# A change to a kernel

A Trainium2 kernel in raw Bass. Each change is traced through the code before it is run; then its result is given, and at the end why.

## The inputs

From the reference program:

~~~python
kernel_name = 'mk_conv_seq_d1_conv_nchw1024_r2_447b41'
_drawn_inputs = setup_inputs
def setup_inputs(seed: int=0):
    np.random.seed(seed)
    _w = jnp.asarray
    def _rec_inputs():
        import jax
        import jax.numpy as jnp
        _gk = jax.random.key(seed)
        x = -4.65e-05 + 0.9999 * jax.random.normal(jax.random.fold_in(_gk, 1), (8, 512, 32, 48), jnp.float32)
        return x
    x = _rec_inputs()
    def _L0_conv_setup():
        import jax, jax.numpy as jnp
        import numpy as np
        EPS = 1e-12
        key = jax.random.key(seed)
        k1, k2, k3, k4 = jax.random.split(key, 4)
        B, C, H, W_sp = (8, 512, 32, 48)
        N = 40
        x = jax.random.normal(k1, (B, C, H, W_sp), dtype=jnp.float32)
        centroids = jax.random.normal(k2, (N, C), dtype=jnp.float32)
        W = jax.random.normal(k3, (C, C), dtype=jnp.float32) * 0.02
        b = jax.random.normal(k4, (C,), dtype=jnp.float32) * 0.02
        return {'x': x, 'centroids': centroids, 'W': W, 'b': b}
    _L0_conv_all = _L0_conv_setup()
    _L0_conv_in = {k: v for k, v in _L0_conv_all.items() if k in ('centroids', 'W', 'b')}
    del _L0_conv_all
    return {'x': x, 'L0_conv_centroids': _L0_conv_in['centroids'], 'L0_conv_W': _L0_conv_in['W'], 'L0_conv_b': _L0_conv_in['b']}
def setup_inputs(seed=0):
    import zlib
    import numpy as np
    out = dict(_drawn_inputs(seed))
    spreads = {}
    factors = {}
    for name, (base, spread) in spreads.items():
        noise = np.random.default_rng([zlib.crc32(name.encode()), seed]).standard_normal(out[name].shape)
        drawn = base * np.exp(spread * noise) if base else spread * noise
        out[name] = jnp.asarray(drawn.astype(out[name].dtype))
    for name, factor in factors.items():
        out[name] = (out[name] * factor).astype(out[name].dtype)
    return out
~~~

## The kernel

This version passes the check below. Lines that stand in the diff are not repeated here, as marked.

~~~python
from contextlib import ExitStack
import numpy as np
import concourse.bass as bass
from concourse import mybir
F32 = mybir.dt.float32
F32R = mybir.dt.float32r
BF16 = mybir.dt.bfloat16
ALU = mybir.AluOpType
ACT = mybir.ActivationFunctionType
AXIS_X = mybir.AxisListType.X
P = 128
BATCH, C, HW, N = 8, 512, 32 * 48, 40
KC = C // P
UNIT = 512
PARTS = HW // UNIT
UNITS = BATCH * PARTS
TILES = UNIT // P
Q = 4
QT = UNIT // Q
BLK = 32
NPAD = 64
HALF = TILES // 2
COPIES = 3
NK = COPIES * N
LAG = 2
EPS = 1e-12
class Step:
    def __init__(self, i, base):
        self.i, self.base = i, base
    def plus(self, n):
        return Step(self.i, self.base + n)
    def times(self, per, plus):
        fixed = per * self.base + plus
        return fixed if self.i is None else self.i * (2 * per) + fixed
def wait(eng, sem, value):
    if isinstance(value, int) and value <= 0:
        return
    eng.wait_ge(sem, value)
def build(nc, x, cent, w, bias, out):
    ctx = ExitStack()
    with ctx:
        def sb(name, shape, dt):
            return ctx.enter_context(nc.sbuf_tensor(name, shape, dt))
        def sem(name):
            return ctx.enter_context(nc.semaphore(name))
        X = [sb(f"x{j}", [P, KC, HW], F32) for j in range(2)]
        XS = [sb(f"xs{j}", [P, C // BLK, QT], F32) for j in range(2)]
# ... lines 48 to 87 stand in the diff
        main = [ctx.enter_context(nc.psum_tensor(f"main{j}", [P, UNIT], F32)) for j in range(2)]
        gat = ctx.enter_context(nc.psum_tensor("gat", [P, 2, UNIT], F32))
        fa = ctx.enter_context(nc.psum_tensor("fa", [P, 2, UNIT], F32))
        fb = ctx.enter_context(nc.psum_tensor("fb", [P, 2, UNIT], F32))
        simP = [fa[:, 0, 0:256], fa[:, 1, 0:256], fa[:, 0, 256:512]]
        simT = fb[:, :, :].rearrange("p a (s h n) -> p (a s h) n", h=2, n=NPAD)
        ohP = fa[:, :, :].rearrange("p a n -> p (a n)").bitcast(BF16)
        sumP, copP = fb[:, 0, :], fb[0:NK, 1, :]
        x_in = [[sem(f"x_in{j}_{u}") for u in range(PARTS)] for j in range(2)]
# ... lines 97 to 102 stand in the diff
        wT_ps, wh_done, wl_done = sem("wt_ps"), sem("wh_done"), sem("wl_done")
# ... lines 104 to 114 stand in the diff
        x_blocks = x.rearrange("b (m j) s -> b j m s", j=BLK)
        out_rows = out.rearrange("b (k p) s -> b p k s", p=P)
        block = ctx.enter_context(nc.Block())
        def wT(k):
            return (main[0][:, :], main[1][:, :], gat[:, 0, :], gat[:, 1, :])[k]
        def par(b, p=0):
            return (b.base + p) % 2
        def conv_unit(b, p):
            d, q = divmod(p - LAG, PARTS)
            bm = b.plus(d)
            return bm, q, bm.i is not None or 0 <= bm.base < BATCH
        def images(eng, body, lo=1, hi=BATCH - 1):
            for n in range(lo):
                body(Step(None, n))
            pairs = (hi - lo) // 2
            with eng.Fori(0, pairs) as i:
                body(Step(i, lo))
                body(Step(i, lo + 1))
            for n in range(lo + 2 * pairs, BATCH):
                body(Step(None, n))
        def index(b):
            return slice(b.base, b.base + 1) if b.i is None else bass.ds(b.times(1, 0), 1)
# ... lines 137 to 143 stand in the diff
            def load_xs(b, u):
                wait(sp, tr_done, b.times(PARTS, u - 1))
                for q in range(Q):
                    at = u * UNIT + q * QT
                    sp.dma_start(XS[par(b, u)][q * BLK:(q + 1) * BLK, :, :],
                                 x_blocks[index(b), :, :, at:at + QT].rearrange("b j m s -> (b j) m s")
                                 ).then_inc(xs_in[par(b, u)], 16)
            def store(b, p):
                bm, u, there = conv_unit(b, p)
                if not there:
                    return
                wait(sp, relu_done, b.times(KC * PARTS, KC * (p - LAG + 1)))
                sp.dma_start(out_rows[index(bm), :, :, u * UNIT:(u + 1) * UNIT].rearrange("b p k s -> (b p) k s"),
                             OUT[par(b, p - LAG)][:, :, :]).then_inc(out_done[par(b, p - LAG)], 16)
            def body(b):
                n1, n2 = b.plus(1), b.plus(2)
                has1 = b.i is not None or n1.base < BATCH
                has2 = b.i is not None or n2.base < BATCH
                store(b.plus(-1), PARTS - 1)
                if has1:
                    load_x(n1, 2)
                    load_xs(n1, 2)
                if has2:
                    load_xs(n2, 0)
                store(b, 0)
                if has2:
                    load_x(n2, 0)
                    load_xs(n2, 1)
                store(b, 1)
                if has2:
# ... lines 174 to 188 stand in the diff
            load_xs(second, 0)
            load_xs(second, 1)
            images(sp, body, 1, BATCH - 2)
            end = Step(None, BATCH)
            store(end.plus(-1), PARTS - 1)
            store(end, 0)
            store(end, 1)
            for j in range(2):
                sp.wait_ge(out_done[j], 16 * (UNITS // 2))
# ... lines 198 to 234 stand in the diff
        def _(dve):
            v_ = nc.vector
            def transpose_unit(b, u):
                wait(dve, xs_in[par(b, u)], unit_loads(b, u))
                wait(dve, c_done, b.times(1, 0))
                v_.transpose(XT[:, u, :, :].rearrange("p t (m j) -> p m t j", j=BLK),
                             XS[par(b, u)][:, :, :]).then_inc(tr_done, 1)
            def unit_loads(b, u):
                fixed = 16 * Q * ((PARTS * b.base + u) // 2 + 1)
                return fixed if b.i is None else b.i * (16 * Q * PARTS) + fixed
            def argmax(b):
                shape = [P, PARTS * TILES, N]
                sims = simT[:, 0:PARTS * TILES, 0:N]
                steps = 4
                wait(dve, simT_done, b.times(1, 1))
                wait(dve, oh_done, b.times(1, 0))
                v_.tensor_reduce(best[:, :], sims, AXIS_X, ALU.max).then_inc(arg_step, 1)
                wait(dve, arg_step, b.times(steps, 1))
                v_.tensor_tensor(tie[:, :, :], sims, best[:, :].unsqueeze(2).to_broadcast(shape),
                                 ALU.is_ge).then_inc(arg_step, 1)
                wait(dve, arg_step, b.times(steps, 2))
                v_.tensor_tensor(rank[:, :, :], tie[:, :, :], weight[:, :].unsqueeze(1).to_broadcast(shape),
                                 ALU.mult).then_inc(arg_step, 1)
                wait(dve, arg_step, b.times(steps, 3))
                v_.tensor_reduce(first[:, :], rank[:, :, :], AXIS_X, ALU.max).then_inc(arg_step, 1)
                wait(dve, arg_step, b.times(steps, 4))
                wait(dve, c_done, b.times(1, 0))
                wait(dve, oh3_done, b.times(1, 0))
                v_.tensor_tensor(oh[:, :, 0:N], rank[:, :, :], first[:, :].unsqueeze(2).to_broadcast(shape),
                                 ALU.is_equal).then_inc(oh_done, 1)
            def averages(b):
                steps = 6
                wait(dve, ohT_done, b.times(1, 1))
                wait(dve, g_ready, b.times(1, 0))
                v_.tensor_scalar(count1[:, :], count[:, :], 1.0, None, ALU.max).then_inc(avg_step, 1)
                wait(dve, avg_step, b.times(steps, 1))
                v_.reciprocal(rcount[:, :], count1[:, :]).then_inc(avg_step, 1)
                wait(dve, avg_step, b.times(steps, 2))
# ... lines 273 to 287 stand in the diff
                wait(dve, hi_done, b.times(PARTS, p - 1))
                wait(dve, lo_done, b.times(PARTS, p - 1))
                k = slice(2 * half, 2 * half + 2)
                v_.tensor_tensor(Z[par(b, p)][:, k, :], gat[:, :, :], X[par(b)][:, k, p * UNIT:(p + 1) * UNIT],
                                 ALU.subtract).then_inc(z_done, 1)
            def scale_delta(b, p):
                z = Z[par(b, p)]
# ... lines 295 to 300 stand in the diff
                j = par(b, p)
                v_.tensor_tensor(YL[j][:, :, :], Z[j][:, :, :], YH[j][:, :, :].bitcast(F32),
                                 ALU.subtract).then_inc(lo_done, 1)
            def body(b):
                nxt = b.plus(1)
                there = b.i is not None or nxt.base < BATCH
                for p in range(PARTS):
                    before, q = (b, p - 1) if p else (b.plus(-1), PARTS - 1)
                    delta(b, p, 0)
                    if there and p == 0:
                        transpose_unit(nxt, 0)
                    if there and p == 1:
                        transpose_unit(nxt, 2)
                    delta(b, p, 1)
                    if there and p == 0:
# ... lines 316 to 324 stand in the diff
            for n in range(N):
                last = v_.memset(weight[:, n:n + 1], float(NPAD - n))
            last.then_inc(const_done, 1)
            v_.memset(cnorm, 0.0).then_inc(craw_done, 1)
            dve.wait_ge(cstat_done, 2)
            s = lambda c: cstat[0:N, c:c + 1]
            v_.tensor_scalar(s(2), s(1), EPS, None, ALU.max).then_inc(cstat_done, 1)
            dve.wait_ge(cstat_done, 3)
            v_.reciprocal(s(3), s(2)).then_inc(cstat_done, 1)
            dve.wait_ge(cstat_done, 4)
            v_.scalar_tensor_tensor(out=s(4), in0=s(0), scalar=s(3), in1=s(2),
                                    op0=ALU.mult, op1=ALU.add).then_inc(cstat_done, 1)
            dve.wait_ge(cstat_done, 5)
            v_.tensor_scalar(s(5), s(4), 0.5, EPS, ALU.mult, ALU.max).then_inc(cstat_done, 1)
            dve.wait_ge(cstat_done, 6)
            v_.reciprocal(s(6), s(5)).then_inc(cstat_done, 1)
            dve.wait_ge(cstat_done, 7)
# ... lines 342 to 354 stand in the diff
        @block.scalar
        def _(act):
# ... lines 357 to 363 stand in the diff
                wait(act, one_done, b.times(PARTS, p + 1))
# ... lines 365 to 373 stand in the diff
                j = par(b, p - LAG)
                wait(act, main_done, b.times(KC * PARTS, KC * (p - LAG) + o + 1))
                if o == 0:
                    fixed = 16 * ((PARTS * b.base + p - LAG) // 2)
                    wait(act, out_done[j], fixed if b.i is None else b.i * (16 * PARTS) + fixed)
                a_.activation(OUT[j][:, o, :], main[o % 2][:, :], ACT.Relu, bias=bcol[:, o:o + 1]
                              ).then_inc(relu_done, 1)
# ... lines 381 to 386 stand in the diff
            def copy_onehot(b):
                wait(act, oh_done, b.times(1, 1))
                wait(act, ohP_done, b.times(1, 0))
                a_.activation(oh3[:, :, :, :], oh[:, :, 0:N].unsqueeze(2).to_broadcast(
                    [P, PARTS * TILES, COPIES, N]), ACT.Copy).then_inc(oh3_done, 1)
            def evacuate_onehot(b):
                wait(act, ohP_done, b.times(1, 1))
                wait(act, g_ready, b.times(1, 0))
                wait(act, gat_done, b.times(KC * PARTS, -KC * PARTS))
                a_.activation(ohT[par(b)][:, :], ohP[0:NK, 0:HW], ACT.Copy, accum_out=count[:, :]
                              ).then_inc(ohT_done, 1)
# ... lines 398 to 404 stand in the diff
                for p in range(PARTS):
                    before, q = (b, p - 1) if p else (b.plus(-1), PARTS - 1)
                    if before.i is not None or before.base >= 0:
                        relu(before, q, 3)
# ... lines 409 to 423 stand in the diff
                        copy_sums(nxt)
                    relu(b, p, 2)
                    exp(b, p)
                    if there and p == 1:
                        copy_onehot(nxt)
            act.wait_ge(c_in, 16)
            a_.activation(csq[0:N, :], craw[0:N, :], ACT.Square, accum_out=cstat[0:N, 0:1]).then_inc(cstat_done, 1)
            act.wait_ge(cstat_done, 1)
            a_.activation(cstat[0:N, 1:2], cstat[0:N, 0:1], ACT.Sqrt).then_inc(cstat_done, 1)
# ... lines 433 to 448 stand in the diff
            relu(end, 0, 0)
            high(end.plus(-1), PARTS - 1)
            for o in (1, 2, 3):
                relu(end, 0, o)
            for o in range(KC):
                relu(end, 1, o)
        @block.tensor
        def _(pe):
            t_ = nc.tensor
            def similarities(b, u):
                loaded = 16 * (b.base // 2 + 1)
                wait(pe, x_in[par(b)][u], loaded if b.i is None else b.i * 16 + loaded)
                wait(pe, ohT_done, b.times(1, 0))
                if u == 2:
                    wait(pe, simS_done, b.times(PARTS, 1))
                rows = X[par(b)]
                for k in range(KC):
                    for h in range(2):
                        toks = rows[:, k, u * UNIT:(u + 1) * UNIT].rearrange("p (q s) -> p q s", q=Q)
                        last = t_.matmul(simP[u][NPAD * h:NPAD * (h + 1), :], cnT[:, k, :],
                                         toks[:, :, h * HALF * BLK:(h + 1) * HALF * BLK],
                                         start=(k == 0), stop=(k == KC - 1))
                last.then_inc(a_done, 1)
            def transpose_sims(b):
                wait(pe, simS_done, b.times(PARTS, PARTS))
                wait(pe, g_ready, b.times(1, 0))
                for u in range(PARTS):
                    for t in range(HALF):
                        s = u * HALF + t
                        last = t_.transpose(fb[:, s // 4, (s % 4) * P:(s % 4 + 1) * P], simS[:, u, t, :], ident[:, :])
                last.then_inc(simT_done, 1)
            def slot(u, t):
                return (u * HALF + t % HALF) * 2 + t // HALF
            def transpose_onehot(b):
                wait(pe, oh3_done, b.times(1, 1))
                wait(pe, simS_done, b.times(PARTS, PARTS))
                for u in range(PARTS):
                    for t in range(TILES):
                        dst = ohP[0:NK, u * UNIT:(u + 1) * UNIT].rearrange("n (q t i) -> n q t i", q=Q, t=TILES)
                        last = t_.transpose(dst[:, :, t, :], oh3[:, slot(u, t), :, :].rearrange("p r n -> p (r n)"),
                                            identb[:, :])
                last.then_inc(ohP_done, 1)
            def sum_clusters(b, units):
                if units[0] == 0:
                    wait(pe, oh_done, b.times(1, 1))
                wait(pe, tr_done, b.times(PARTS, units[-1] + 1))
                for u in units:
                    for t in range(HALF):
                        for h in range(2):
                            tile = HALF * h + t
                            last = t_.matmul(sumP[NPAD * h:NPAD * (h + 1), :], oh[:, slot(u, tile), :],
                                             XT[:, u, tile, :], start=(u == 0 and t == 0),
                                             stop=(u == PARTS - 1 and t == HALF - 1))
# ... lines 502 to 510 stand in the diff
                if half == 0:
                    wait(pe, exp_done, b.times(PARTS, p))
                    wait(pe, z_done, b.times(2 * PARTS, 2 * p))
                else:
                    wait(pe, z_done, b.times(2 * PARTS, 2 * p + 1))
                for j in range(2):
                    k = 2 * half + j
                    t_.matmul(gat[:, j, :], G[:, k * P:(k + 1) * P], ohT[par(b)][:, p * UNIT:(p + 1) * UNIT],
# ... lines 519 to 526 stand in the diff
                j = par(b, p - LAG)
                if o == 0:
                    wait(pe, hi_done, b.times(PARTS, p - LAG + 1))
                    wait(pe, lo_done, b.times(PARTS, p - LAG + 1))
                wait(pe, relu_done, b.times(KC * PARTS, KC * (p - LAG) + o - 1))
                cols = slice(o * P, (o + 1) * P)
                for k in range(KC):
                    t_.matmul(main[o % 2][:, :], WH[:, k, cols], YH[j][:, k, :], start=(k == 0), stop=False)
                    t_.matmul(main[o % 2][:, :], WH[:, k, cols], YL[j][:, k, :], start=False, stop=False)
                    last = t_.matmul(main[o % 2][:, :], WL[:, k, cols], YH[j][:, k, :], start=False,
                                     stop=(k == KC - 1))
                last.then_inc(main_done, 1)
            def body(b):
# ... lines 540 to 546 stand in the diff
                        similarities(nxt, 2)
                    if there and p == 2:
# ... lines 549 to 555 stand in the diff
                        sum_clusters(nxt, [1, 2])
                    convolve(b, p, 1)
                    if there and p == 1:
                        transpose_sims(nxt)
                    convolve(b, p, 2)
                    if there and p == 2:
# ... lines 562 to 579 stand in the diff
                similarities(b0, u)
# ... lines 581 to 586 stand in the diff
            end = Step(None, BATCH)
            for p in range(LAG):
                for o in range(KC):
                    convolve(end, p, o)
def kernel(x, L0_conv_centroids, L0_conv_W, L0_conv_b):
    import concourse.bacc as bacc
    from concourse.bass_utils import run_bass_kernel_spmd
    nc = bacc.Bacc("TRN2", target_bir_lowering=False, num_devices=1)
    x = np.asarray(x)
    shape = x.shape
    arrays = {
        "x": np.ascontiguousarray(x).reshape(BATCH, C, HW),
        "centroids": np.ascontiguousarray(L0_conv_centroids),
        "w": np.ascontiguousarray(L0_conv_W),
        "bias": np.ascontiguousarray(L0_conv_b),
    }
    args = [nc.dram_tensor(n, a.shape, F32, kind="ExternalInput").ap() for n, a in arrays.items()]
    out = nc.dram_tensor("out", (BATCH, C, HW), F32, kind="ExternalOutput").ap()
    build(nc, *args, out)
    got = run_bass_kernel_spmd(nc, [arrays], core_ids=[0])
    return got.results[0]["out"].reshape(shape)
~~~

## The check

Each version is built for the chip and then run in the instruction-level simulator with its race detector on. The run must end, and the outputs must be finite and agree with the reference within bounds. A version can fail by a data race, a semaphore race, a deadlock, NaN or inf, wrong values, a read of memory that it has not written, or a refusal by the build. The simulator fills memory that was never written with NaN and refuses most reads of bytes that still belong to an earlier tile.

## Change 1, to the kernel above

~~~diff
--- before.py
+++ after.py
@@ -48,40 +48,44 @@
         XT = sb("xt", [P, PARTS, TILES, C], F32)
         Z = [sb(f"z{j}", [P, KC, UNIT], F32) for j in range(2)]
         SQ = sb("sq", [P, KC, UNIT], F32)
+        SH = sb("sh", [P, UNIT], F32R)
+        SL = sb("sl", [P, UNIT], F32R)
         YH = [sb(f"yh{j}", [P, KC, UNIT], F32R) for j in range(2)]
         YL = [sb(f"yl{j}", [P, KC, UNIT], F32R) for j in range(2)]
         WH = sb("wh", [P, KC, C], F32R)
         WL = sb("wl", [P, KC, C], F32R)
         OUT = [sb(f"o{j}", [P, KC, UNIT], F32) for j in range(2)]
         alpha = sb("alpha", [P, UNIT], F32)
-        simS = sb("sim_s", [P, PARTS, HALF, P], F32)
+        work = sb("work", [P, 2, C], F32)
+        simS = work[:, :, :].rearrange("p a c -> p (a c)")[:, 0:PARTS * HALF * P].rearrange(
+            "p (u t s) -> p u t s", u=PARTS, t=HALF)
+        avg, rest = work[0:NK, 0, :], work[0:NK, 1, :]
         oh = sb("oh", [P, PARTS * TILES, NPAD], F32)
         oh3 = sb("oh3", [P, PARTS * TILES, COPIES, N], BF16)
         ohT = [sb(f"oht{j}", [NK, HW], BF16) for j in range(2)]
-        sums = sb("sums", [P, C], F32)
-        avg = sb("avg", [NK, C], F32)
-        rest = sb("rest", [NK, C], F32)
-        part1 = sb("part1", [NK, C], BF16)
-        part2 = sb("part2", [NK, C], BF16)
+        sumsH = sb("sums_h", [P, C], F32R)
+        sumsL = sb("sums_l", [P, C], F32R)
+        tie_part = sb("tie_part", [P, C], BF16)
+        part = tie_part[0:NK, :]
+        tie = tie_part[:, 0:PARTS * TILES * N].rearrange("p (t n) -> p t n", n=N)
         G = sb("g", [NK, C], BF16)
-        count = sb("count", [NK, 1], F32)
-        count1 = sb("count1", [NK, 1], F32)
-        rcount = sb("rcount", [NK, 1], F32)
+        cols = sb("cols", [P, 6], F32)
+        count, count1, rcount = (cols[0:NK, j:j + 1] for j in range(3))
+        below2, below3 = cols[0:NK, 3:4], cols[0:NK, 4:5]
+        warm = cols[:, 5:6]
         best = sb("best", [P, PARTS * TILES], F32)
-        tie = sb("tie", [P, PARTS * TILES, N], BF16)
         rank = sb("rank", [P, PARTS * TILES, N], BF16)
         first = sb("first", [P, PARTS * TILES], BF16)
         cnT = sb("cn_t", [P, KC, NPAD], F32)
         bcol = sb("bcol", [P, KC], F32)
         ident = sb("ident", [P, P], F32)
         identb = sb("identb", [P, P], BF16)
-        ones = sb("ones", [P, P], F32)
-        select = sb("select", [P, COPIES, N], F32)
+        ones = sb("ones", [P, P], F32R)
+        select = sb("select", [P, COPIES, N], F32R)
         weight = sb("weight", [P, N], BF16)
-        below2 = sb("below2", [NK, 1], F32)
-        below3 = sb("below3", [NK, 1], F32)
         cstat = sb("cstat", [NPAD, 8], F32)
         Wraw = OUT[0]
+        select0 = OUT[1][:, 0, 0:NK].rearrange("p (r n) -> p r n", r=COPIES)
         craw = SQ[0:NPAD, 0, :]
         cnorm = SQ[0:NPAD, 1, :]
         csq = SQ[0:NPAD, 2, :]
@@ -97,6 +101,7 @@
         xs_in = [sem(f"xs_in{j}") for j in range(2)]
         w_in, c_in, b_in = sem("w_in"), sem("c_in"), sem("b_in")
         out_done = [sem(f"out_done{j}") for j in range(2)]
+        warm_done = sem("warm_done")
         const_done, ident_done = sem("const_done"), sem("ident_done")
         craw_done, cstat_done, cn_done, cnT_ps, cnT_done = (
             sem("craw_done"), sem("cstat_done"), sem("cn_done"), sem("cnt_ps"), sem("cnt_done"))
@@ -104,11 +109,14 @@
         a_done, simS_done, simT_done = sem("a_done"), sem("sims_done"), sem("simt_done")
         arg_step, oh_done, oh3_done = sem("arg_step"), sem("oh_done"), sem("oh3_done")
         ohP_done, ohT_done = sem("ohp_done"), sem("oht_done")
-        tr_done, c_done, sums_done, cop_done = sem("tr_done"), sem("c_done"), sem("sums_done"), sem("cop_done")
+        tr_done, c_done, cop_done = sem("tr_done"), sem("c_done"), sem("cop_done")
+        sumsH_done, sumsL_done = sem("sumsh_done"), sem("sumsl_done")
         avg_step, g_ready = sem("avg_step"), sem("g_ready")
-        gat_done, z_done, sq_done, add_step, s_done = (
-            sem("gat_done"), sem("z_done"), sem("sq_done"), sem("add_step"), sem("s_done"))
-        one_done, exp_done, za_done, y_done = sem("one_done"), sem("exp_done"), sem("za_done"), sem("y_done")
+        gat_done, z_done, sq_done = sem("gat_done"), sem("z_done"), sem("sq_done")
+        add01_done, add23_done, s_done, sh_done, sl_done = (
+            sem("add01_done"), sem("add23_done"), sem("s_done"), sem("sh_done"), sem("sl_done"))
+        y01_done, y23_done = sem("y01_done"), sem("y23_done")
+        one_done, exp_done, za_done = sem("one_done"), sem("exp_done"), sem("za_done")
         hi_done, lo_done, main_done, relu_done = (
             sem("hi_done"), sem("lo_done"), sem("main_done"), sem("relu_done"))
         x_rows = x.rearrange("b (k p) s -> b p k s", p=P)
@@ -137,7 +145,8 @@
         @block.sync
         def _(sp):
             def load_x(b, u):
-                wait(sp, y_done, b.times(PARTS, u + 1 - 2 * PARTS))
+                wait(sp, y01_done, b.times(PARTS, u + 1 - 2 * PARTS))
+                wait(sp, y23_done, b.times(PARTS, u + 1 - 2 * PARTS))
                 sp.dma_start(X[par(b)][:, :, u * UNIT:(u + 1) * UNIT],
                              x_rows[index(b), :, :, u * UNIT:(u + 1) * UNIT].rearrange("b p k s -> (b p) k s")
                              ).then_inc(x_in[par(b)][u], 16)
@@ -174,15 +183,14 @@
                     load_x(n2, 1)
             sp.dma_start(craw[0:N, :], cent).then_inc(c_in, 16)
             first_image = Step(None, 0)
-            load_x(first_image, 0)
-            sp.dma_start(Wraw[:, :, :], w.rearrange("(k p) c -> p k c", p=P)).then_inc(w_in, 16)
-            load_x(first_image, 1)
+            for u in range(PARTS):
+                load_x(first_image, u)
             load_xs(first_image, 0)
-            load_x(first_image, 2)
             load_xs(first_image, 1)
             with nc.allow_non_contiguous_dma(reason="512 bias values, once"):
                 sp.dma_start(bcol[:, :], bias.rearrange("(k p) -> p k", p=P)).then_inc(b_in, 16)
             load_xs(first_image, 2)
+            sp.dma_start(Wraw[:, :, :], w.rearrange("(k p) c -> p k c", p=P)).then_inc(w_in, 16)
             second = first_image.plus(1)
             load_x(second, 0)
             load_x(second, 1)
@@ -198,37 +206,36 @@
         @block.gpsimd
         def _(pool):
             pool.memset(ident[:, :], 0.0).then_inc(ident_done, 1)
-            pool.memset(ones[:, :], 1.0).then_inc(const_done, 1)
-            pool.memset(select[:, :, :], 0.0).then_inc(ident_done, 1)
+            pool.memset(ones[:, :].bitcast(F32), 1.0).then_inc(const_done, 1)
+            pool.memset(select0[:, :, :], 0.0).then_inc(ident_done, 1)
             pool.memset(below2[:, :], 0.0).then_inc(ident_done, 1)
             pool.memset(below3[:, :], 0.0).then_inc(ident_done, 1)
             pool.wait_ge(ident_done, 4)
             pool.affine_select(out=ident[:, :], in_=ident[:, :], compare_op=ALU.not_equal, fill=1.0,
                                base=0, pattern=[[-1, P]], channel_multiplier=1).then_inc(ident_done, 1)
-            pool.affine_select(out=select[:, :, :], in_=select[:, :, :], compare_op=ALU.not_equal, fill=1.0,
+            pool.affine_select(out=select0[:, :, :], in_=select0[:, :, :], compare_op=ALU.not_equal, fill=1.0,
                                base=0, pattern=[[0, COPIES], [-1, N]], channel_multiplier=1).then_inc(ident_done, 1)
             for m, rows in ((below2, N), (below3, 2 * N)):
                 pool.affine_select(out=m[:, :], in_=m[:, :], compare_op=ALU.is_gt, fill=-1.0,
                                    base=rows, pattern=[[0, 1]], channel_multiplier=-1).then_inc(const_done, 1)
             pool.wait_ge(ident_done, 6)
-            pool.affine_select(out=select[:, :, :], in_=select[:, :, :], compare_op=ALU.not_equal, fill=1.0,
+            pool.affine_select(out=select0[:, :, :], in_=select0[:, :, :], compare_op=ALU.not_equal, fill=1.0,
                                base=-NPAD, pattern=[[0, COPIES], [-1, N]], channel_multiplier=1
-                               ).then_inc(const_done, 1)
+                               ).then_inc(ident_done, 1)
             pool.tensor_copy(identb[:, :], ident[:, :]).then_inc(const_done, 1)
+            pool.wait_ge(ident_done, 7)
+            pool.tensor_copy(select[:, :, :], select0[:, :, :]).then_inc(const_done, 1)
             def y_add(b, p):
                 wait(pool, za_done, b.times(PARTS, p + 1))
-                z = Z[par(b, p)]
-                pool.tensor_tensor(z[:, :, :], z[:, :, :], X[par(b)][:, :, p * UNIT:(p + 1) * UNIT],
-                                   ALU.add).then_inc(y_done, 1)
+                z = Z[par(b, p)][:, 0:2, :]
+                pool.tensor_tensor(z, z, X[par(b)][:, 0:2, p * UNIT:(p + 1) * UNIT], ALU.add).then_inc(y01_done, 1)
             def body(b):
                 for p in range(PARTS):
                     before, q = (b, p - 1) if p else (b.plus(-1), PARTS - 1)
                     if before.i is not None or before.base >= 0:
                         y_add(before, q)
-                    wait(pool, sq_done, b.times(2 * PARTS, 2 * p + 2))
-                    pool.tensor_tensor(SQ[:, 0:2, :], SQ[:, 0:2, :], SQ[:, 2:4, :], ALU.add).then_inc(add_step, 1)
-                    wait(pool, add_step, b.times(PARTS, p + 1))
-                    pool.tensor_tensor(SQ[:, 0, :], SQ[:, 0, :], SQ[:, 1, :], ALU.add).then_inc(s_done, 1)
+                    wait(pool, sq_done, b.times(2 * PARTS, 2 * p + 1))
+                    pool.tensor_tensor(SQ[:, 0, :], SQ[:, 0, :], SQ[:, 1, :], ALU.add).then_inc(add01_done, 1)
             images(pool, body)
             y_add(Step(None, BATCH - 1), PARTS - 1)
         @block.vector
@@ -273,15 +280,15 @@
                 wait(dve, cop_done, b.times(1, 1))
                 v_.tensor_scalar(avg[:, :], copP, rcount[:, :], None, ALU.mult).then_inc(avg_step, 1)
                 wait(dve, avg_step, b.times(steps, 3))
-                v_.tensor_copy(part1[:, :], avg[:, :]).then_inc(avg_step, 1)
+                v_.tensor_copy(part[:, :], avg[:, :]).then_inc(avg_step, 1)
                 wait(dve, avg_step, b.times(steps, 4))
-                v_.scalar_tensor_tensor(out=rest[:, :], in0=part1[:, :], scalar=below2[:, :], in1=avg[:, :],
+                v_.scalar_tensor_tensor(out=rest[:, :], in0=part[:, :], scalar=below2[:, :], in1=avg[:, :],
                                         op0=ALU.mult, op1=ALU.add).then_inc(avg_step, 1)
                 wait(dve, avg_step, b.times(steps, 5))
-                v_.tensor_copy(part2[:, :], rest[:, :]).then_inc(avg_step, 1)
+                v_.tensor_copy(part[:, :], rest[:, :]).then_inc(avg_step, 1)
                 wait(dve, avg_step, b.times(steps, 6))
                 wait(dve, gat_done, b.times(KC * PARTS, 0))
-                v_.scalar_tensor_tensor(out=G[:, :], in0=part2[:, :], scalar=below3[:, :], in1=rest[:, :],
+                v_.scalar_tensor_tensor(out=G[:, :], in0=part[:, :], scalar=below3[:, :], in1=rest[:, :],
                                         op0=ALU.mult, op1=ALU.add).then_inc(g_ready, 1)
             def delta(b, p, half):
                 wait(dve, gat_done, b.times(KC * PARTS, KC * p + 2 * half + 2))
@@ -295,6 +302,23 @@
                 wait(dve, exp_done, b.times(PARTS, p + 1))
                 v_.tensor_tensor(z[:, :, :], z[:, :, :], alpha[:, :].unsqueeze(1).to_broadcast([P, KC, UNIT]),
                                  ALU.mult).then_inc(za_done, 1)
+                wait(dve, za_done, b.times(PARTS, p + 1))
+                v_.tensor_tensor(z[:, 2:4, :], z[:, 2:4, :], X[par(b)][:, 2:4, p * UNIT:(p + 1) * UNIT],
+                                 ALU.add).then_inc(y23_done, 1)
+            def add_squares(b, p):
+                wait(dve, sq_done, b.times(2 * PARTS, 2 * p + 2))
+                v_.tensor_tensor(SQ[:, 2, :], SQ[:, 2, :], SQ[:, 3, :], ALU.add).then_inc(add23_done, 1)
+                wait(dve, add23_done, b.times(PARTS, p + 1))
+                wait(dve, add01_done, b.times(PARTS, p + 1))
+                v_.tensor_tensor(SQ[:, 0, :], SQ[:, 0, :], SQ[:, 2, :], ALU.add).then_inc(s_done, 1)
+            def low_sum(b, p):
+                wait(dve, sh_done, b.times(PARTS, p + 1))
+                wait(dve, one_done, b.times(PARTS, p))
+                v_.tensor_tensor(SL[:, :], SQ[:, 0, :], SH[:, :].bitcast(F32), ALU.subtract).then_inc(sl_done, 1)
+            def low_clusters(b):
+                wait(dve, sumsH_done, b.times(1, 1))
+                wait(dve, cop_done, b.times(1, 0))
+                v_.tensor_tensor(sumsL[:, :], sumP, sumsH[:, :].bitcast(F32), ALU.subtract).then_inc(sumsL_done, 1)
             def low(b, p):
                 wait(dve, hi_done, b.times(PARTS, p + 1))
                 wait(dve, main_done, b.times(KC * PARTS, KC * (p - 1)))
@@ -316,9 +340,12 @@
                         transpose_unit(nxt, 1)
                     if before.i is not None or before.base >= 0:
                         low(before, q)
+                    add_squares(b, p)
+                    low_sum(b, p)
                     if there and p == 1:
                         argmax(nxt)
                     if there and p == 2:
+                        low_clusters(nxt)
                         averages(nxt)
                     scale_delta(b, p)
             v_.memset(oh[:, :, :], 0.0).then_inc(const_done, 1)
@@ -342,13 +369,14 @@
             dve.wait_ge(craw_done, 1)
             v_.tensor_scalar(cnorm[0:N, :], craw[0:N, :], s(6), None, ALU.mult).then_inc(cn_done, 1)
             transpose_unit(Step(None, 0), 0)
+            dve.wait_ge(const_done, 8)
+            argmax(Step(None, 0))
+            transpose_unit(Step(None, 0), 1)
+            transpose_unit(Step(None, 0), 2)
+            low_clusters(Step(None, 0))
             for k in range(KC):
                 dve.wait_ge(wh_done, k + 1)
                 v_.tensor_tensor(WL[:, k, :], wT(k), WH[:, k, :].bitcast(F32), ALU.subtract).then_inc(wl_done, 1)
-            transpose_unit(Step(None, 0), 1)
-            transpose_unit(Step(None, 0), 2)
-            dve.wait_ge(const_done, 7)
-            argmax(Step(None, 0))
             averages(Step(None, 0))
             images(dve, body)
             low(Step(None, BATCH - 1), PARTS - 1)
@@ -357,7 +385,7 @@
             a_ = nc.scalar
             def square(b, p, half):
                 wait(act, z_done, b.times(2 * PARTS, 2 * p + half + 1))
-                wait(act, one_done, b.times(PARTS, p))
+                wait(act, sl_done, b.times(PARTS, p))
                 k = slice(2 * half, 2 * half + 2)
                 a_.activation(SQ[:, k, :], Z[par(b, p)][:, k, :], ACT.Square).then_inc(sq_done, 1)
             def exp(b, p):
@@ -365,9 +393,14 @@
                 wait(act, za_done, b.times(PARTS, p))
                 a_.activation(alpha[:, :], gat[:, 0, :], ACT.Exp, scale=-1.0 / C).then_inc(exp_done, 1)
             def high(b, p):
-                wait(act, y_done, b.times(PARTS, p + 1))
+                wait(act, y01_done, b.times(PARTS, p + 1))
+                wait(act, y23_done, b.times(PARTS, p + 1))
                 wait(act, main_done, b.times(KC * PARTS, KC * (p - 1)))
                 a_.activation(YH[par(b, p)][:, :, :], Z[par(b, p)][:, :, :], ACT.Copy).then_inc(hi_done, 1)
+            def high_sum(b, p):
+                wait(act, s_done, b.times(PARTS, p + 1))
+                wait(act, one_done, b.times(PARTS, p))
+                a_.activation(SH[:, :], SQ[:, 0, :], ACT.Copy).then_inc(sh_done, 1)
             def relu(b, p, o):
                 if not conv_unit(b, p)[2]:
                     return
@@ -381,6 +414,7 @@
             def copy_sims(b, u):
                 wait(act, a_done, b.times(PARTS, u + 1))
                 wait(act, simT_done, b.times(1, 0))
+                wait(act, g_ready, b.times(1, 0))
                 a_.activation(simS[:, u, :, :].rearrange("p t (q i) -> p q t i", q=Q),
                               simP[u].rearrange("p (q t i) -> p q t i", q=Q, t=HALF), ACT.Copy
                               ).then_inc(simS_done, 1)
@@ -398,7 +432,7 @@
             def copy_sums(b):
                 wait(act, c_done, b.times(1, 1))
                 wait(act, cop_done, b.times(1, 0))
-                a_.activation(sums[:, :], sumP, ACT.Copy).then_inc(sums_done, 1)
+                a_.activation(sumsH[:, :], sumP, ACT.Copy).then_inc(sumsH_done, 1)
             def body(b):
                 nxt = b.plus(1)
                 there = b.i is not None or nxt.base < BATCH
@@ -409,15 +443,16 @@
                     square(b, p, 0)
                     if there and p == 1:
                         copy_sims(nxt, 2)
+                    if before.i is not None or before.base >= 0:
+                        high(before, q)
                     relu(b, p, 0)
                     square(b, p, 1)
                     if there and p == 0:
                         copy_sims(nxt, 0)
                     if there and p == 2:
                         evacuate_onehot(nxt)
-                    if before.i is not None or before.base >= 0:
-                        high(before, q)
                     relu(b, p, 1)
+                    high_sum(b, p)
                     if there and p == 0:
                         copy_sims(nxt, 1)
                     if there and p == 2:
@@ -433,16 +468,17 @@
             act.wait_ge(cnT_ps, 1)
             a_.activation(cnT[:, :, :], fb[:, 0, 0:KC * NPAD].rearrange("p (k n) -> p k n", k=KC),
                           ACT.Copy).then_inc(cnT_done, 1)
+            b0 = Step(None, 0)
+            for u in range(PARTS):
+                copy_sims(b0, u)
+            a_.activation(warm[:, :], cnT[:, 0, 0:1], ACT.Exp).then_inc(warm_done, 1)
+            copy_onehot(b0)
+            evacuate_onehot(b0)
+            copy_sums(b0)
             for k in range(KC):
                 act.wait_ge(wT_ps, k + 1)
                 a_.activation(WH[:, k, :], wT(k), ACT.Copy).then_inc(wh_done, 1)
             act.wait_ge(b_in, 16)
-            b0 = Step(None, 0)
-            for u in range(PARTS):
-                copy_sims(b0, u)
-            copy_onehot(b0)
-            evacuate_onehot(b0)
-            copy_sums(b0)
             images(act, body, 3)
             end = Step(None, BATCH)
             relu(end.plus(-1), PARTS - 1, 3)
@@ -502,9 +538,11 @@
                 if units[-1] == PARTS - 1:
                     last.then_inc(c_done, 1)
             def add_halves(b):
-                wait(pe, sums_done, b.times(1, 1))
-                t_.matmul(copP, select[:, :, :].rearrange("p r n -> p (r n)"), sums[:, :],
-                          start=True, stop=True).then_inc(cop_done, 1)
+                wait(pe, sumsH_done, b.times(1, 1))
+                wait(pe, sumsL_done, b.times(1, 1))
+                rows = select[:, :, :].rearrange("p r n -> p (r n)")
+                t_.matmul(copP, rows, sumsH[:, :], start=True, stop=False)
+                t_.matmul(copP, rows, sumsL[:, :], start=False, stop=True).then_inc(cop_done, 1)
             def gather(b, p, half):
                 wait(pe, g_ready, b.times(1, 1))
                 wait(pe, ohT_done, b.times(1, 1))
@@ -519,8 +557,10 @@
                               start=True, stop=True).then_inc(gat_done, 1)
             def sum_squares(b, p):
                 wait(pe, z_done, b.times(2 * PARTS, 2 * p + 2))
-                wait(pe, s_done, b.times(PARTS, p + 1))
-                t_.matmul(gat[:, 0, :], ones[:, :], SQ[:, 0, :], start=True, stop=True).then_inc(one_done, 1)
+                wait(pe, sh_done, b.times(PARTS, p + 1))
+                wait(pe, sl_done, b.times(PARTS, p + 1))
+                t_.matmul(gat[:, 0, :], ones[:, :], SH[:, :], start=True, stop=False)
+                t_.matmul(gat[:, 0, :], ones[:, :], SL[:, :], start=False, stop=True).then_inc(one_done, 1)
             def convolve(b, p, o):
                 if not conv_unit(b, p)[2]:
                     return
@@ -540,7 +580,10 @@
                 nxt = b.plus(1)
                 there = b.i is not None or nxt.base < BATCH
                 for p in range(PARTS):
+                    alone = not conv_unit(b, p)[2]
                     gather(b, p, 0)
+                    if alone:
+                        gather(b, p, 1)
                     if there and p == 0:
                         similarities(nxt, 0)
                     if there and p == 1:
@@ -549,7 +592,8 @@
                         transpose_onehot(nxt)
                         sum_clusters(nxt, [0])
                     convolve(b, p, 0)
-                    gather(b, p, 1)
+                    if not alone:
+                        gather(b, p, 1)
                     if there and p == 0:
                         similarities(nxt, 1)
                     if there and p == 2:
@@ -562,18 +606,13 @@
                         add_halves(nxt)
                     sum_squares(b, p)
                     convolve(b, p, 3)
-            pe.wait_ge(const_done, 7)
+            pe.wait_ge(const_done, 8)
             pe.wait_ge(ident_done, 6)
             pe.wait_ge(cn_done, 1)
             for k in range(KC):
                 last = t_.transpose(fb[:, 0, k * NPAD:(k + 1) * NPAD], cnorm[:, k * P:(k + 1) * P],
                                     ident[0:NPAD, 0:NPAD])
             last.then_inc(cnT_ps, 1)
-            pe.wait_ge(w_in, 16)
-            for k in range(KC):
-                for o in range(KC):
-                    last = t_.transpose(wT(k)[:, o * P:(o + 1) * P], Wraw[:, o, k * P:(k + 1) * P], ident[:, :])
-                last.then_inc(wT_ps, 1)
             b0 = Step(None, 0)
             pe.wait_ge(cnT_done, 1)
             for u in range(PARTS):
@@ -581,6 +620,11 @@
             transpose_sims(b0)
             transpose_onehot(b0)
             sum_clusters(b0, [0, 1, 2])
+            pe.wait_ge(w_in, 16)
+            for k in range(KC):
+                for o in range(KC):
+                    last = t_.transpose(wT(k)[:, o * P:(o + 1) * P], Wraw[:, o, k * P:(k + 1) * P], ident[:, :])
+                last.then_inc(wT_ps, 1)
             add_halves(b0)
             pe.wait_ge(wl_done, KC)
             images(pe, body)
~~~

### Trace

1. The diff in order:
 - Buffers: adds `SH`, `SL` (F32R) and `work`, which holds `simS`, `avg` and `rest`. `sums` becomes `sumsH`/`sumsL`, `tie_part` holds `tie` and `part`, and `cols` holds five small columns plus `warm`. `ones` and `select` become F32R, and `select0` lies in `OUT[1]`.
 - Semaphores: `warm_done`, `sumsH_done`/`sumsL_done`, `add01_done`/`add23_done`, `sh_done`/`sl_done` and `y01_done`/`y23_done` replace `sums_done`, `add_step` and `y_done`.
 - Sync: `load_x` waits on both y semaphores; the weight load moves later.
 - GpSimd: `select0` is built, then copied to `select`; the last `affine_select` now increments `ident_done`; `y_add` covers k 0:2; one add of squares remains.
 - Vector: `part` is reused; adds the 2:4 half of y, `add_squares`, `low_sum` and `low_clusters`; the prologue is reordered with `dve.wait_ge(const_done, 8)`.
 - Scalar: adds `high_sum`; `high` moves earlier; `copy_sims` waits `g_ready`; a `warm` activation is added; the prologue is reordered.
 - Tensor: two-term `add_halves` and `sum_squares` into `copP` and `gat`; `gather` may move; `pe.wait_ge(const_done, 8)`; the weight transposes move later.

2. Space, since the kernel is near the limit. Per partition in KiB: X 48, XS 16, XT 24, Z 16, SQ 8, SH and SL 4, YH and YL 32, WH and WL 16, OUT 16, alpha 2, work 4, oh 3, ohT 6, sumsH and sumsL 4, tie_part 1, G 1, cnT 1: 202 KiB, or 206848 bytes. The rest in bytes: oh3 2880, cols 24, best 48, rank 960, first 24, bcol 16, ident 512, identb 256, ones 512, select 480, weight 80, cstat 32: 5824. The total is 212672 bytes. The Trainium skill (SBUF) gives about 208 KiB usable, or 212992 bytes. It fits, but only narrowly. Rounding each tensor up to 32 bytes costs 64 more, so it still fits.

3. Views. `simS` takes 3·2·128 = 768 of `work`'s 1024 columns; `tie` takes 12·40 = 480 of 512. Both are in bounds. Can `avg` overwrite `simS` before it is read? `averages` starts with `wait(dve, ohT_done, b.times(1, 1))`, which follows one-hot copies that need `argmax` and hence `simT_done`. In the other direction, `copy_sims(nxt, u)` waits `g_ready` at `b.times(1, 0)`, all averages of earlier images. Closed both ways.

4. `tie` and `part`. The next image's `tie` write follows `simT_done`, whose transposes wait `g_ready` at the previous image's averages. The second write of `part` waits `avg_step` 5, the increment of the `rest` operation that read the first. Closed by that wait.

5. Setup counts for `ident_done`: memsets of `ident`, `select0`, `below2` and `below3` give 4, meeting `pool.wait_ge(ident_done, 4)`. The two `affine_select` calls on `ident` and `select0` give 6, meeting the wait at 6. The third, on `select0`, gives 7, meeting the new wait at 7. GpSimd runs through its setup.

6. Setup counts for `const_done`, first in the code before the change: `ones` 1; the loop over `below2` and `below3` 2; the last `select` `affine_select` 1; `identb` 1; on Vector the `oh` memset 1 and, after the `weight` loop, `last.then_inc(const_done, 1)` 1. That is 7, exactly its `wait_ge(const_done, 7)`.

7. The same count after the change:
 - `pool.memset(ones[:, :].bitcast(F32), 1.0).then_inc(const_done, 1)`: 1.
 - The `below2`, `below3` loop: 3.
 - The last `select0` `affine_select` now ends `).then_inc(ident_done, 1)`: still 3.
 - `identb`: 4.
 - `pool.tensor_copy(select[:, :, :], select0[:, :, :]).then_inc(const_done, 1)`: 5.
 - Vector `oh`: 6.
 - Vector `weight`, one increment on the last of forty memsets: 7.
 The copy replaced the increment that the `affine_select` gave up; it did not add one.

8. Could an eighth increment lie elsewhere? Every omitted range of the base listing stands in the diff, so all of the text is visible. The Scalar prologue increments `cstat_done`, `cnT_done`, `simS_done`, `warm_done`, `oh3_done`, `ohT_done`, `sumsH_done` and `wh_done`. `v_.memset(cnorm, 0.0)` goes to `craw_done`. Sync increments only load and store semaphores. None touches `const_done`, and nothing increments it inside `images`. The final value is 7.

9. Who waits for 8? The Tensor queue opens with `pe.wait_ge(const_done, 8)`, before the centroid transposes that would raise `cnT_ps`. Vector reaches `dve.wait_ge(const_done, 8)` after its `transpose_unit(Step(None, 0), 0)`. Neither wait can be met. Scalar then stops at `act.wait_ge(cnT_ps, 1)`. GpSimd enters `images` and stops in `body` at `sq_done` 1. Sync stops at `load_xs(first_image, 2)`, whose `tr_done` wait is 1 and is met, then at `load_xs(second, 0)`, which wants `tr_done` 2. All five queues stand still.

10. Remaining places, briefly. Steady state: `high_sum(b, p)` follows `relu(b, p, 1)`, and `add_squares` needs only the squares and the GpSimd sum, both earlier. `low_sum` precedes `argmax`, which does not feed `high_sum` of the same part. `low_clusters` at p = 2 needs `copy_sums`, and `add_halves` follows on Tensor ahead of `sum_squares`. No cycle there. `SQ` is protected by `sl_done` before the next squares.

11. Does anything fail earlier? `ones` is written through a F32 view and read by the matmul as F32R; the Trainium skill does not say whether the build objects to that. 1.0 needs no rounding, so its value is safe. Before the stop, the engines touch only constants, centroid statistics, XT's first unit and loads. `select0` in `OUT[1]` has GpSimd as its only user by then, with ordered steps. `craw` and `cnorm` keep their old waits. No race appears in that prefix.

12. The deciding fact is a count that holds on every schedule: seven increments of `const_done` against two waits for eight, one of them at the head of the Tensor queue. The remaining doubts, tight space and the bitcast memset, are only possible and have no line showing a refusal. The forecast is a hang in the setup, before any output is stored.

Verdict before the run: it deadlocks (chance of passing: 2 in 100).

### Result

The version deadlocked.

~~~text
DeadlockException: Deadlock detected!
simulate(): machine quiescent with 22 timeline(s) still parked — deadlock:
  core 0 I-1128: parked on SemWait { wait: SyncWait { sync_type: semaphore, id: 119, ant_name: Some("cnt_ps"), wait_mode: sem_ge_imm, wait_value: Some(1), wait_reg: None }, receive_overhead_ns: 8 }
  core 0 I-1829: parked on SemWait { wait: SyncWait { sync_type: semaphore, id: 114, ant_name: Some("const_done"), wait_mode: sem_ge_imm, wait_value: Some(8), wait_reg: None }, receive_overhead_ns: 12 }
  core 0 I-426: parked on SemWait { wait: SyncWait { sync_type: semaphore, id: 141, ant_name: Some("sq_done"), wait_mode: sem_ge_imm, wait_value: Some(1), wait_reg: None }, receive_overhead_ns: 35 }
[cut]
~~~

## Trying a fix

Steps 7 to 9 found this: `const_done` tops out at 7. Parked `const_done` 8 is a setup wait, `cnt_ps` 1 is Scalar's, and `sq_done` 1 is GpSimd's; the message is cut there. Both waits must ask for 7, since no eighth producer is missing.

~~~diff
--- before.py
+++ after.py
@@ -370,5 +370,5 @@
             v_.tensor_scalar(cnorm[0:N, :], craw[0:N, :], s(6), None, ALU.mult).then_inc(cn_done, 1)
             transpose_unit(Step(None, 0), 0)
-            dve.wait_ge(const_done, 8)
+            dve.wait_ge(const_done, 7)
             argmax(Step(None, 0))
             transpose_unit(Step(None, 0), 1)
@@ -607,5 +607,5 @@
                     sum_squares(b, p)
                     convolve(b, p, 3)
-            pe.wait_ge(const_done, 8)
+            pe.wait_ge(const_done, 7)
             pe.wait_ge(ident_done, 6)
             pe.wait_ge(cn_done, 1)
~~~

Seven is the sum of all increments, so both waits still cover `ones`, both masks, `identb`, the finished `select` copy, `oh` and `weight`. No space is added. The reordered prologue runs in dependency order: similarities, argmax, one-hot copies, cluster sums, then weight transposes. The build already accepted the F32R views. What remains at risk is a race or a rounding error in the newly reached steady state, where recounting the printed waits shows no cycle. Chance of passing: 88 in 100.

The patched version passed the check.

The pass confirms that seven increments satisfy both waits and that the reordered setup and the steady state run to the end in the simulator; the patched version was not run on a chip. The patch cures the fault. It adds no order and gives up no part of the change. The two hunks were tested only together, so the run does not prove either alone, but each lowers a wait that the count cannot meet.

## Why change 1 failed

The deciding rule is that a `wait_ge` for more than all increments of its semaphore is never met; it follows from the code's count. Before the change the waits equalled the total, so meeting them required every increment of `const_done`. At 7 they do so again, the copy into `select` included. A chip would hang too: the Trainium skill's page on hangs lists unsatisfiable semaphore waits as a cause.

The trace in hindsight. The forecast was right. Steps 7 to 9 decided it, and they hold. Step 2's 212672 bytes and step 4's `avg_step` 5 recount correctly. The doubts that step 12 keeps, about space and the bitcast memset, are settled for the builder, since the program reached the simulator. The failing run did not reach step 10's steady state; the patched version passed with those lines unchanged.

To carry over. When a change raises a wait, or adds, drops or moves an increment, recount every increment of that semaphore in the new code, and compare the total with each wait on it. An increment that the same change moved to another semaphore no longer counts.
